# First layer's ELU residual sum moved from Vector to GpSimd, with the ELU constant folded into the last layer's beta2 row

A Trainium2 kernel in raw Bass, reviewed for correctness before it was run.

## The reference

~~~python
import numpy as np
import jax
import jax.numpy as jnp
def _softmax(x, axis=-1):
    return jax.nn.softmax(x, axis=axis)
def _gelu(x):
    return jax.nn.gelu(x, approximate=True)
def _silu(x):
    return jax.nn.silu(x)
def _sigmoid(x):
    return jax.nn.sigmoid(x)
def _layernorm(x, axis=-1, eps=1e-05):
    m = jnp.mean(x, axis=axis, keepdims=True)
    v = jnp.var(x, axis=axis, keepdims=True)
    return (x - m) / jnp.sqrt(v + eps)
def _scatter_add(tgt, idx, src, axis=0):
    return tgt.at[idx].add(src)
def _segment_sum(src, seg, n):
    return jax.ops.segment_sum(src, seg, n)
kernel_name = 'mk_adj_preln_d2_adj_r2_726514'
def setup_inputs(seed: int=0):
    np.random.seed(seed)
    _w = jnp.asarray
    def _rec_inputs():
        import jax
        import jax.numpy as jnp
        _gk = jax.random.key(seed)
        x = 7.22e-05 + 1 * jax.random.normal(jax.random.fold_in(_gk, 1), (128, 128, 256), jnp.float32)
        _w = (1.0 + jnp.arange(128, dtype=jnp.float32)) ** (-0.5)
        _w = _w / _w.mean()
        _pij = jnp.clip(0.03125 * _w[:, None] * _w[None, :], 0.0, 1.0)
        _a = jax.random.uniform(jax.random.fold_in(_gk, 2), (128, 128, 128)) < _pij
        adj = _a.astype(jnp.int32)
        return (x, adj)
    x, adj = _rec_inputs()
    def _L0_gnn_setup():
        import jax, jax.numpy as jnp
        import numpy as np
        ALPHA = 0.2
        NEG_INF = -1000000000.0
        key = jax.random.key(seed)
        k1, k2, k3, k4 = jax.random.split(key, 4)
        B, N, IN, OUT = (8, 1024, 256, 32)
        graph_input = jax.random.normal(k1, (B, N, IN), dtype=jnp.float32)
        adj = jax.random.randint(k2, (B, N, N), 0, 2, dtype=jnp.int32)
        W_fc = jax.random.normal(k3, (OUT, IN), dtype=jnp.float32) * (1.0 / np.sqrt(IN))
        W_attn = jax.random.normal(k4, (1, 2 * OUT), dtype=jnp.float32) * (1.0 / np.sqrt(2 * OUT))
        return {'graph_input': graph_input, 'adj': adj, 'W_fc': W_fc, 'W_attn': W_attn}
    _L0_gnn_all = _L0_gnn_setup()
    _L0_gnn_in = {k: v for k, v in _L0_gnn_all.items() if k in ('W_fc', 'W_attn')}
    del _L0_gnn_all
    def _L1_gnn_setup():
        import jax, jax.numpy as jnp
        import numpy as np
        L = 3
        D = 256
        B, N = (8, 512)
        EPS = 1e-05
        def layernorm(x, gamma, beta):
            mu = jnp.mean(x, axis=-1, keepdims=True)
            var = jnp.var(x, axis=-1, keepdims=True)
            return (x - mu) * jax.lax.rsqrt(var + EPS) * gamma + beta
        key = jax.random.key(seed)
        ks = jax.random.split(key, 12)
        s = 1.0 / np.sqrt(D)
        node_features = jax.random.normal(ks[0], (B, N, D), dtype=jnp.float32)
        adjacency_matrix = jax.random.randint(ks[1], (B, N, N), 0, 2, dtype=jnp.int32)
        return {'node_features': node_features, 'adjacency_matrix': adjacency_matrix, 'attn_w': jax.random.normal(ks[2], (L, 2 * D), dtype=jnp.float32) * (1.0 / np.sqrt(2 * D)), 'attn_b': jax.random.normal(ks[3], (L,), dtype=jnp.float32) * 0.01, 'W1': jax.random.normal(ks[4], (L, D, 4 * D), dtype=jnp.float32) * s, 'b1': jnp.zeros((L, 4 * D), dtype=jnp.float32), 'W2': jax.random.normal(ks[5], (L, 4 * D, D), dtype=jnp.float32) * (1.0 / np.sqrt(4 * D)), 'b2': jnp.zeros((L, D), dtype=jnp.float32), 'g1': jnp.ones((L, D), dtype=jnp.float32), 'beta1': jnp.zeros((L, D), dtype=jnp.float32), 'g2': jnp.ones((L, D), dtype=jnp.float32), 'beta2': jnp.zeros((L, D), dtype=jnp.float32)}
    _L1_gnn_all = _L1_gnn_setup()
    _L1_gnn_in = {k: v for k, v in _L1_gnn_all.items() if k in ('attn_w', 'attn_b', 'W1', 'b1', 'W2', 'b2', 'g1', 'beta1', 'g2', 'beta2')}
    del _L1_gnn_all
    return {'x': x, 'adj': adj, 'L0_gnn_W_fc': _L0_gnn_in['W_fc'], 'L0_gnn_W_attn': _L0_gnn_in['W_attn'], 'L1_gnn_attn_w': _L1_gnn_in['attn_w'], 'L1_gnn_attn_b': _L1_gnn_in['attn_b'], 'L1_gnn_W1': _L1_gnn_in['W1'], 'L1_gnn_b1': _L1_gnn_in['b1'], 'L1_gnn_W2': _L1_gnn_in['W2'], 'L1_gnn_b2': _L1_gnn_in['b2'], 'L1_gnn_g1': _L1_gnn_in['g1'], 'L1_gnn_beta1': _L1_gnn_in['beta1'], 'L1_gnn_g2': _L1_gnn_in['g2'], 'L1_gnn_beta2': _L1_gnn_in['beta2']}
def reference(x, adj, L0_gnn_W_fc, L0_gnn_W_attn, L1_gnn_attn_w, L1_gnn_attn_b, L1_gnn_W1, L1_gnn_b1, L1_gnn_W2, L1_gnn_b2, L1_gnn_g1, L1_gnn_beta1, L1_gnn_g2, L1_gnn_beta2):
    import jax
    import jax.numpy as jnp
    def _L0_gnn_ref(graph_input, adj, W_fc, W_attn):
        import jax, jax.numpy as jnp
        import numpy as np
        ALPHA = 0.2
        NEG_INF = -1000000000.0
        h = jnp.einsum('bni,oi->bno', graph_input, W_fc)
        out_dim = W_fc.shape[0]
        a1 = W_attn[0, :out_dim]
        a2 = W_attn[0, out_dim:]
        f1 = jnp.einsum('bno,o->bn', h, a1)
        f2 = jnp.einsum('bno,o->bn', h, a2)
        scores = jax.nn.leaky_relu(f1[:, :, None] + f2[:, None, :], negative_slope=ALPHA)
        scores = jnp.where(adj == 0, NEG_INF, scores)
        attn = jax.nn.softmax(scores, axis=2)
        h_prime = jnp.einsum('bnm,bmi->bni', attn, graph_input)
        return jax.nn.elu(h_prime)
    def _L1_gnn_ref(node_features, adjacency_matrix, attn_w, attn_b, W1, b1, W2, b2, g1, beta1, g2, beta2):
        import jax, jax.numpy as jnp
        import numpy as np
        L = 3
        D = 256
        B, N = (8, 512)
        EPS = 1e-05
        def layernorm(x, gamma, beta):
            mu = jnp.mean(x, axis=-1, keepdims=True)
            var = jnp.var(x, axis=-1, keepdims=True)
            return (x - mu) * jax.lax.rsqrt(var + EPS) * gamma + beta
        n = adjacency_matrix.shape[-1]
        mask = adjacency_matrix.astype(jnp.float32) + jnp.eye(n, dtype=jnp.float32) > 0
        x = node_features
        d = x.shape[-1]
        for l in range(attn_w.shape[0]):
            si = x @ attn_w[l, :d]
            sj = x @ attn_w[l, d:]
            scores = si[:, :, None] + sj[:, None, :] + attn_b[l]
            scores = jnp.where(scores >= 0, scores, 0.2 * scores)
            scores = jnp.where(mask, scores, -jnp.inf)
            attn = jax.nn.softmax(scores, axis=-1)
            agg = jnp.einsum('bij,bjd->bid', attn, x)
            h = layernorm(x + agg, g1[l], beta1[l])
            ff = jax.nn.gelu(h @ W1[l] + b1[l], approximate=False) @ W2[l] + b2[l]
            x = layernorm(h + ff, g2[l], beta2[l])
        return x
    h = jnp.maximum(_layernorm(x, axis=-1), 0.0)
    x = x + _L0_gnn_ref(h, adj, L0_gnn_W_fc, L0_gnn_W_attn)
    h = jnp.maximum(_layernorm(x, axis=-1), 0.0)
    x = x + _L1_gnn_ref(h, adj, L1_gnn_attn_w, L1_gnn_attn_b, L1_gnn_W1, L1_gnn_b1, L1_gnn_W2, L1_gnn_b2, L1_gnn_g1, L1_gnn_beta1, L1_gnn_g2, L1_gnn_beta2)
    return x
_drawn_inputs = setup_inputs
def setup_inputs(seed=0):
    import zlib
    import numpy as np
    out = dict(_drawn_inputs(seed))
    spreads = {'L1_gnn_b1': (0.0, 0.1),
     'L1_gnn_b2': (0.0, 0.1),
     'L1_gnn_g1': (1.0, 0.2),
     'L1_gnn_beta1': (0.0, 0.1),
     'L1_gnn_g2': (1.0, 0.2),
     'L1_gnn_beta2': (0.0, 0.1)}
    factors = {'L1_gnn_attn_b': 64.0}
    for name, (base, spread) in spreads.items():
        noise = np.random.default_rng([zlib.crc32(name.encode()), seed]).standard_normal(out[name].shape)
        drawn = base * np.exp(spread * noise) if base else spread * noise
        out[name] = jnp.asarray(drawn.astype(out[name].dtype))
    for name, factor in factors.items():
        out[name] = (out[name] * factor).astype(out[name].dtype)
    return out
~~~

## The kernel before

This version passed the check below.

Parts that the change does not touch are left out, as marked.

~~~python
from contextlib import ExitStack
import concourse.bass as bass
from concourse import mybir
ALU = mybir.AluOpType
ACT = mybir.ActivationFunctionType
AX = mybir.AxisListType.X
F32 = mybir.dt.float32
F32R = mybir.dt.float32r
BF16 = mybir.dt.bfloat16
I32 = mybir.dt.int32
P = 128
T = 4
EPS = 1e-5
SLOPE = 0.2
BIG = 2.0 ** 100
class Step:
    def __init__(self, s, off=0, off0=0):
        self.s, self.off, self.off0 = s, off, off0
    def nth(self, unit, per=1, j=None):
        return unit * per + (per if j is None else j) + self.off * per
    def nth0(self, group, per=1, j=None):
        return group * per + (per if j is None else j) + self.off0 * per
def build(nc, x, adj, w_fc, w_attn0, attn_w, attn_b, w1, b1, w2, b2, g1, beta1, g2, beta2, out):
    B, N, D = x.shape
    L = w1.shape[0]
    F = w1.shape[2]
    O = w_fc.shape[0]
    K1 = D // P
    C = F // P
    G = B // T
    CH = 8
    PER = L * CH
    FILL = 7
    U = L * G
    assert N == P and K1 == 2 and C == 8 and L == 3 and G % CH == 0
    def layer(n):
        return n % PER // CH
    def group(n):
        return n // PER * CH + n % CH
    x_u = x.rearrange("(g t) n d -> g n t d", t=T)
    adj_u = adj.rearrange("(g t) n m -> g n t m", t=T)
    out_u = out.rearrange("(g t) n d -> g n t d", t=T)
    xs_u = nc.dram_tensor("x_scratch", (L * G, P, T, D), F32, kind="Internal").ap()
    r_u = nc.dram_tensor("r_scratch", (G, P, T, D), F32, kind="Internal").ap()
    m_u = nc.dram_tensor("m_scratch", (G, P, T, P // 2), I32, kind="Internal").ap()
    ctx = ExitStack()
    with ctx:
        def sb(name, shape, dt=F32):
            return ctx.enter_context(nc.sbuf_tensor(name, shape, dt))
        def sem(name):
            return ctx.enter_context(nc.semaphore(name))
# ... lines 52 to 58 left out
        g2_row = sb("g2_row", [P, L, D])
        beta2_row = sb("beta2_row", [P, L, D])
        aw_row = sb("aw_row", [P, L, 2 * D])
        ab_col = sb("ab_col", [P, L])
# ... lines 63 to 103 left out
        h0 = [sb(f"h0_{i}", [P, T, D]) for i in range(2)]
        elu_r = sb("elu_r", [P, T, D])
        et0 = sb("et0", [P, T, P])
        e0 = sb("e0", [P, T, P])
# ... lines 108 to 123 left out
        HC = C // 2
        raw1 = [xb, [ub, vb]]
        raw2 = [hb, [xo, elu_r]]
        bank = [ctx.enter_context(nc.psum_tensor(f"bank{i}", [P, 512], F32)) for i in range(4)]
        ps_y = bank[2:4]
        turn = [0, 2, 3, 1, 2, 0, 3, 1]
        ps_s = ctx.enter_context(nc.psum_tensor("ps_s", [P, T * P], F32))
        ps_s0 = ctx.enter_context(nc.psum_tensor("ps_s0", [P, T * P], F32))
        ps_u = [ctx.enter_context(nc.psum_tensor(f"ps_u{i}", [P, 512], F32)) for i in range(2)]
# ... lines 133 to 150 left out
        xin_in = sem("xin_in")
        xr_in = sem("xr_in")
        r_out = sem("r_out")
        masks_sum = sem("masks_sum")
# ... lines 155 to 202 left out
        elu_parts = sem("elu_parts")
        elu_sum = sem("elu_sum")
        x1_ready = sem("x1_ready")
        st3_ready = sem("st3_ready")
        mv3_ready = sem("mv3_ready")
# ... lines 208 to 219 left out
        def early_step(v):
            return v - FILL if v < CH else 2 + L * (v - CH)
        stage_of = {early_step(v) + j: {} for v in range(G) for j in range(4)}
        for v in range(G):
# ... lines 224 to 233 left out
        XO_IDLE = 5
        def ahead(v):
            return v > CH
        def only_middle(s):
            return middle(s) is not None and early(s) is None and late(s) is None
        def residual_x(v):
            return xin[1] if v < CH else xin[0]
        def made(v):
            return xo if v < XO_IDLE else xin[1] if v < CH else h0[v % 2]
        def low_done(eng, st, s, c):
            eng.wait_ge(g_lo_ready, st.nth(s, C, c + 1))
# ... lines 245 to 248 left out
        def steps(eng, body, rest, s_rest):
            for s in range(-FILL, PER):
                if s == s_rest:
                    rest()
                body(Step(s))
            n = G // CH - 2
            with eng.Fori(0, n) as i:
                i = nc.s_assert_within(i, 0, n - 1, skip_runtime_bounds_check_because="the loop ends before n")
                for s in range(PER, 2 * PER):
                    body(Step(s, i * PER, i * CH))
            for s in range(U - PER, U + 2):
                body(Step(s))
        def by_graph(eng, dst, src, other, op):
            for t in range(T):
                ins = eng.tensor_tensor(dst[:, t, :], src[:, t, :], other(t), op)
            return ins
        def affine(eng, st, u):
            l = layer(u)
            last = l == L - 1
            eng.wait_ge(z2_ready, st.nth(u))
            by_graph(eng, xo, xo, lambda t: g2_row[:, l, :], ALU.mult).then_inc(xo_scaled, 1)
            eng.wait_ge(xo_scaled, st.nth(u))
            by_graph(eng, xo, xo, lambda t: beta2_row[:, l, :], ALU.add).then_inc(xo_shifted if last else xo_ready, 1)
        def residual(eng, st, u):
            if layer(u) == L - 1:
                eng.wait_ge(xo_shifted, st.nth0(group(u)))
                eng.wait_ge(r_in, 16 * st.nth0(group(u)))
                by_graph(eng, xo, xo, lambda t: xin[1][:, t, :], ALU.add).then_inc(xo_ready, 1)
        block = ctx.enter_context(nc.Block())
        @block.sync
        def _(sp):
# ... lines 280 to 300 left out
            def rest():
# ... lines 302 to 309 left out
                sp.dma_start(g2_row[:, :, :], spread(g2)).then_inc(rows_in, 16)
                sp.dma_start(beta2_row[:, :, :], spread(beta2)).then_inc(rows_in, 16)
            raw_weights(0)
            raw_weights(1)
            def body(st):
                s = st.s
                v0, v1, v2, v3 = early(s), middle(s), late(s), end(s)
                if v3 is not None and v3 < CH:
                    sp.wait_ge(x1_ready, st.nth0(v3))
                    sp.dma_start(pick(r_u, st, v3), elu_r[:, :, :]).then_inc(r_out, 16)
                if v0 is not None and not ahead(v0):
                    if v0:
                        sp.wait_ge(h0_ready, st.nth0(v0 - 1))
                    sp.dma_start(xin[0][:, :, :], pick(x_u, st, v0)).then_inc(xin_in, 16)
                if v2 is not None and v2 <= XO_IDLE:
                    if v2:
                        sp.wait_ge(x1_ready, st.nth0(v2 - 1))
                    sp.dma_start(xin[1][:, :, :], pick(x_u, st, v2)).then_inc(xr_in, 16)
                if s == -3:
                    sp.wait_ge(w_hi_ready, 2 * K1 * L)
                    sp.wait_ge(w_ready, 2 * K1 * L)
                    sp.wait_ge(b1_ps, L)
                if live(s + 3):
                    if live(s + 2):
                        sp.wait_ge(scores_ready, st.nth(s + 2))
                    sp.dma_start(m1[(s + 3) % 2][:, :, :].bitcast(I32), pick(m_u, st, group(s + 3))).then_inc(m_in, 16)
                    if layer(s + 3) == 0 and (group(s + 3) < CH or group(s + 3) == G - 1):
                        sp.wait_ge(h_out, 16 * st.nth0(group(s + 3)))
                    if live(s + 1):
# ... lines 339 to 341 left out
                if live(s - 2):
                    if s >= PER and live(s + 4) and layer(s + 4) == 0 and group(s + 4) % CH == CH - 1:
                        sp.wait_ge(h_out, 16 * st.nth0(group(s + 4)))
                    sp.wait_ge(xo_ready, st.nth(s - 2))
# ... lines 346 to 355 left out
                if v3 is not None:
# ... lines 357 to 359 left out
                    sp.dma_start(pick(xs_u, st, v3), made(v3)[:, :, :]).then_inc(h_out, 16)
                if v2 is not None and XO_IDLE < v2 < CH:
                    sp.wait_ge(h_out, 16 * st.nth0(v2 - 1))
                    sp.dma_start(xin[1][:, :, :], pick(x_u, st, v2)).then_inc(xr_in, 16)
                if v1 is not None:
                    sp.wait_ge(masks_ready, st.nth0(v1))
                    sp.dma_start(pick(m_u, st, v1), m_new[:, :, :].bitcast(I32)).then_inc(m_out, 16)
                if v2 is not None and v2 >= CH:
                    sp.wait_ge(x1_ready, st.nth0(v2))
                    sp.dma_start(pick(r_u, st, v2), elu_r[:, :, :]).then_inc(r_out, 16)
                v = early(s + 1)
                if v is not None and ahead(v):
# ... lines 372 to 378 left out
        def _(pe):
# ... lines 380 to 411 left out
            def body(st):
# ... lines 413 to 450 left out
                if live(s + 1):
                    pe.wait_ge(et_ready, st.nth(s + 1))
                    if late(s - 1) is not None:
                        pe.wait_ge(elu_sum, st.nth0(late(s - 1)))
                    if live(s):
                        pe.wait_ge(zt_lo_ready, st.nth(s))
# ... lines 457 to 485 left out
                if v2 is not None:
# ... lines 487 to 489 left out
                    elif late(s - 1) is not None:
                        pe.wait_ge(elu_sum, st.nth0(late(s - 1)))
                    aggregate(et0, h0[v2 % 2], agg0_done)
                second(2)
# ... lines 494 to 496 left out
                second(3)
            steps(pe, body, lambda: bias_shift(2), -FILL + 2)
        @block.scalar
        def _(act):
# ... lines 501 to 522 left out
            def body(st):
                s = st.s
                v0, v1, v2, v3 = early(s), middle(s), late(s), end(s)
                def turned0():
                    if v2 is not None:
                        act.wait_ge(et0_ps, st.nth0(v2))
                        if v2:
                            act.wait_ge(agg0_done, st.nth0(v2 - 1, T))
                        act.activation(et0.rearrange("p t m -> p (t m)"), ps_s0[:, :], ACT.Copy).then_inc(et0_ready, 1)
                if live(s):
                    for c in range(C):
                        act.wait_ge(ff1_done, st.nth(s, C, c + 1))
                        block_in = bank[turn[c]][:, :]
                        bias = b1_eff[:, layer(s), c:c + 1]
                        act.activation(g_hi[:, c, :], block_in, ACT.Gelu, bias=bias).then_inc(g_hi_ready, 1)
                        act.wait_ge(g_hi_ready, st.nth(s, C, c + 1))
                        act.activation(block_in, block_in, ACT.Gelu, bias=bias).then_inc(gelu_done, 1)
                        if c == 1:
                            turned0()
                else:
                    turned0()
                if live(s + 1):
                    act.wait_ge(zt_ps, st.nth(s + 1))
                    for k in range(K1):
                        act.activation(zt_hi[:, k, :], ps_u[k][:, :], ACT.Copy).then_inc(zt_hi_ready, 1)
                if live(s + 2):
                    act.wait_ge(cc_ready, st.nth(s + 2))
                    exps(e1, ps_s, cc).then_inc(e12_ready, 1)
                if v1 is not None:
                    act.wait_ge(cc0_ready, st.nth0(v1))
                    if v1:
                        act.wait_ge(et0_ps, st.nth0(v1 - 1))
                    exps(e0, ps_s0, cc0).then_inc(e12_0_ready, 1)
                if v0 is not None:
                    act.wait_ge(nm4_ready, st.nth0(v0))
                    if v0 >= 2:
                        act.wait_ge(agg0_done, st.nth0(v0 - 2, T))
                    if v0 >= CH + 2:
                        act.wait_ge(h_out, 16 * st.nth0(v0 - 2))
                    normed(h0[v0 % 2], xin[0], rs4, nm4, ACT.Relu).then_inc(h0_ready, 1)
                if live(s - 1):
                    act.wait_ge(nm2_ready, st.nth(s - 1))
                    if live(s - 2):
                        act.wait_ge(y_out, 16 * st.nth(s - 2))
                    else:
                        act.wait_ge(h_out, 16 * XO_IDLE)
                    normed(xo, vb, rs2, nm2, ACT.Identity).then_inc(z2_ready, 1)
                if v3 is not None:
                    act.wait_ge(nm3_ready, st.nth0(v3))
                    normed(made(v3), elu_r, rs3, nm3, ACT.Relu).then_inc(x_made, 1)
                if v2 is not None:
                    act.wait_ge(rinv0_ready, st.nth0(v2))
                    if v2:
                        act.wait_ge(r_out, 16 * st.nth0(v2 - 1))
                        act.wait_ge(x_made, st.nth0(v2 - 1))
                    for t in range(T):
                        if t % 2 == 0:
                            act.wait_ge(agg0_done, st.nth0(v2, T, t + 2))
                        src = ps_u[t // 2][:, t % 2 * D:(t % 2 + 1) * D]
                        act.activation(elu_r[:, t, :], src, ACT.Relu, scale=rinv0[:, t:t + 1])
                        a = act.activation(src, src, ACT.Exp, scale=rinv0[:, t:t + 1])
                        if t % 2 == 1:
                            a.then_inc(elu_parts, 1)
                if live(s + 2):
                    act.wait_ge(et_ps, st.nth(s + 2))
                    if live(s + 1):
                        act.wait_ge(agg_done, st.nth(s + 1, T))
                    act.activation(et.rearrange("p t m -> p (t m)"), ps_s[:, :], ACT.Copy).then_inc(et_ready, 1)
            steps(act, body, lambda: high_halves(2), -FILL + 2)
        @block.vector
        def _(dve):
            done = [0]
            def link(ins):
                done[0] += 1
                ins.then_inc(pro, 1)
                dve.wait_ge(pro, done[0])
            link(dve.memset(neg_half[:, :], -0.5))
            dve.wait_ge(const_in, 16 * 5)
            dve.wait_ge(v_ps, 1)
            link(dve.tensor_copy(v_row.rearrange("p a d -> p (a d)"), ps_s[:, :]))
            def low_halves(l):
                dve.wait_ge(w_in[l], 16 * 2 * K1)
                for k in range(K1):
                    dve.wait_ge(w_hi_ready, 2 * (K1 * l + k) + 1)
                    dve.scalar_tensor_tensor(out=w1_lo[:, l, k, :], in0=raw1[l % 2][k].rearrange("p t d -> p (t d)"),
                                             scalar=g1_col[:, l, k:k + 1], in1=w1_hi[:, l, k, :].bitcast(F32),
                                             op0=ALU.mult, op1=ALU.subtract).then_inc(w_ready, 1)
                    dve.wait_ge(w_hi_ready, 2 * (K1 * l + k) + 2)
                    dve.tensor_tensor(w2_lo[:, l, k * HC:(k + 1) * HC, :], raw2[l % 2][k][:, :, :],
                                      w2_hi[:, l, k * HC:(k + 1) * HC, :].bitcast(F32),
                                      ALU.subtract).then_inc(w_ready, 1)
            def biases(l0, l1):
                dve.wait_ge(b1_ps, l1)
                dve.tensor_tensor(b1_eff[:, l0:l1, :].rearrange("p l c -> p (l c)"), bank[0][:, l0 * C:l1 * C],
                                  b1_col[:, l0:l1, :].rearrange("p l c -> p (l c)"), ALU.add).then_inc(b1_ready, 1)
            def rest():
                low_halves(2)
                biases(2, L)
                dve.wait_ge(rows_in, 16 * 7)
                link(dve.tensor_tensor(bb_row[:, :, :], bb_row[:, :, :], xo[:, 0:L, :], ALU.add))
            dve.wait_ge(ident_ready, 3)
            low_halves(0)
            low_halves(1)
            biases(0, 2)
            def branch_biases(nth, u, scores, sm, dot, cols, per_head, steps_sem, ready):
                dve.tensor_reduce(sm[:, 0, :], scores.rearrange("p (t m) -> p t m", t=T), AX, ALU.max)
                if per_head is None:
                    dve.tensor_copy(sm[:, 1, :], dot[:, 0, :]).then_inc(steps_sem, 1)
                else:
                    dve.tensor_scalar(sm[:, 1, :], dot[:, 0, :], per_head, None, ALU.add).then_inc(steps_sem, 1)
                dve.wait_ge(steps_sem, nth(u, 3, 1))
                dve.tensor_tensor(sm[:, 2, :], sm[:, 0, :], sm[:, 1, :], ALU.add).then_inc(steps_sem, 1)
                dve.wait_ge(steps_sem, nth(u, 3, 2))
                dve.scalar_tensor_tensor(out=sm[:, 3, :], in0=sm[:, 2, :], scalar=SLOPE, in1=sm[:, 2, :],
                                         op0=ALU.mult, op1=ALU.max).then_inc(steps_sem, 1)
                dve.wait_ge(steps_sem, nth(u, 3, 3))
                dve.tensor_tensor(cols[:, 0, :], sm[:, 1, :], sm[:, 3, :], ALU.subtract)
                dve.scalar_tensor_tensor(out=cols[:, 1, :], in0=sm[:, 1, :], scalar=SLOPE, in1=sm[:, 3, :],
                                         op0=ALU.mult, op1=ALU.subtract).then_inc(ready, 1)
            def weights(nth, u, e, scores, rs, ri, e12, e_done, r_done):
                dve.wait_ge(e12, nth(u))
                for t in range(T):
                    ins = dve.scalar_tensor_tensor(out=e[:, t, :], in0=e[:, t, :], scalar=1.0,
                                                   in1=scores[:, t * P:(t + 1) * P], op0=ALU.mult, op1=ALU.max,
                                                   accum_out=rs[:, t:t + 1])
                ins.then_inc(e_done, 1)
                dve.wait_ge(e_done, nth(u))
                dve.reciprocal(ri[:, :], rs[:, :]).then_inc(r_done, 1)
            def row_dots(nth, u, dot, rows, vec, ready, graphs=range(T)):
                for t in graphs:
                    for j in range(2):
                        if t:
                            dve.wait_ge(ready, nth(u, 2 * T, 2 * t + j - 1))
                        dve.tensor_tensor_reduce(junk[:, j, :], rows[:, t, :], vec(j), 1.0, 0.0,
                                                 ALU.mult, ALU.add, dot[:, j, t:t + 1]).then_inc(ready, 1)
            def statistics(rows, st_t, ready):
                for t in range(T):
                    ins = dve.bn_stats(st_t[:, t, :], rows[:, t, :])
                ins.then_inc(ready, 1)
            def moments(st_t, mv, mv_ready):
                for t in range(T):
                    ins = dve.bn_aggr(mv[:, t, :], st_t[:, t, :])
                ins.then_inc(mv_ready, 1)
            def variance(nth, u, mv, ve, mv_ready, ve_ready):
                dve.wait_ge(mv_ready, nth(u))
                dve.tensor_scalar(ve[:, :], mv[:, :, 1], EPS, None, ALU.add).then_inc(ve_ready, 1)
            def shift(nth, u, mv, rs, nm, rs_ready, nm_ready):
                dve.wait_ge(rs_ready, nth(u))
                dve.scalar_tensor_tensor(out=nm[:, :], in0=mv[:, :, 0], scalar=-1.0, in1=rs[:, :],
                                         op0=ALU.mult, op1=ALU.mult).then_inc(nm_ready, 1)
            def body(st):
                s = st.s
                v0, v1, v2, v3 = early(s), middle(s), late(s), end(s)
                def g_low(c):
                    if live(s):
                        dve.wait_ge(gelu_done, st.nth(s, C, c + 1))
                        dve.tensor_tensor(g_lo[:, c, :], bank[turn[c]][:, :], g_hi[:, c, :].bitcast(F32),
                                          ALU.subtract).then_inc(g_lo_ready, 1)
                def first_biases():
                    if v1 is not None:
                        dve.wait_ge(scores0_ready, st.nth0(v1))
                        branch_biases(st.nth0, v1, ps_s0, small0, dots0, cc0, None, max0_steps, cc0_ready)
                def mask_sums():
                    if v1 is not None:
                        dve.wait_ge(adj_in, 16 * st.nth0(v1))
                        if v1:
                            dve.wait_ge(m_out, 16 * st.nth0(v1 - 1))
                        dve.tensor_tensor(m_new[:, :, :], adj_i[:, :, :],
                                          eye_i[:, :].unsqueeze(1).to_broadcast((P, T, P)), ALU.add).then_inc(masks_sum, 1)
                def next_dots(graphs):
                    if live(s + 3):
                        if graphs[0] == 0:
                            dve.wait_ge(x_in, 16 * st.nth(s + 3))
                            if live(s + 1):
                                dve.wait_ge(h_scaled, st.nth(s + 1))
                                dve.wait_ge(zt_ps, st.nth(s + 1))
                        l3 = layer(s + 3)
                        row_dots(st.nth, s + 3, dots[(s + 3) % 2], xb[(s + 3) % 2],
                                 lambda j: aw_row[:, l3, j * D:(j + 1) * D], dots_ready, graphs)
                def second_statistics():
                    if live(s - 1):
                        dve.wait_ge(v_done, st.nth(s - 1, 2))
                        statistics(vb, st2, st2_ready)
                        dve.wait_ge(st2_ready, st.nth(s - 1))
                def second_variance():
                    if live(s - 1):
                        moments(st2, mv2, mv2_ready)
                        variance(st.nth, s - 1, mv2, ve2, mv2_ready, ve2_ready)
                if live(s - 1):
                    dve.wait_ge(h_ready, st.nth(s - 1))
                    if live(s - 2):
                        dve.wait_ge(z2_ready, st.nth(s - 2))
                    for r in range(2):
                        dve.wait_ge(ff2_done, st.nth(s - 1, T, 2 * r + 2))
                        dve.tensor_tensor(vb[:, 2 * r:2 * r + 2, :], ps_y[r].rearrange("p (t d) -> p t d", d=D),
                                          hb[(s - 1) % 2][:, 2 * r:2 * r + 2, :], ALU.add).then_inc(v_done, 1)
                g_low(0)
                if live(s + 1):
                    dve.wait_ge(rinv_ready, st.nth(s + 1))
                    if live(s):
                        dve.wait_ge(h_ready, st.nth(s))
                        dve.wait_ge(zt_ps, st.nth(s))
                    if live(s + 2):
                        dve.wait_ge(dots_ready, st.nth(s + 2, 2 * T))
                    if early(s - 1) is not None:
                        dve.wait_ge(dots0_ready, st.nth0(early(s - 1), 2 * T))
                    for t in range(T):
                        if t % 2 == 0:
                            dve.wait_ge(agg_done, st.nth(s + 1, T, t + 2))
                        ins = dve.scalar_tensor_tensor(
                            out=ub[:, t, :], in0=ps_u[t // 2][:, t % 2 * D:(t % 2 + 1) * D],
                            scalar=rinv[:, t:t + 1], in1=xb[(s + 1) % 2][:, t, :], op0=ALU.mult, op1=ALU.add)
                    ins.then_inc(u_done, 1)
                    dve.wait_ge(u_done, st.nth(s + 1))
                    statistics(ub, st1, st1_ready)
                    dve.wait_ge(st1_ready, st.nth(s + 1))
                g_low(1)
                if live(s + 1):
                    if not live(s):
                        dve.tensor_copy(spare[:, 2:2 + T], neg_half[:, :])
                    moments(st1, mv1, mv1_ready)
                    variance(st.nth, s + 1, mv1, ve1, mv1_ready, ve1_ready)
                if live(s + 2):
                    dve.wait_ge(scores_ready, st.nth(s + 2))
                    if live(s + 1):
                        dve.wait_ge(e12_ready, st.nth(s + 1))
                    l2 = layer(s + 2)
                    branch_biases(st.nth, s + 2, ps_s, small, dots[s % 2], cc, ab_col[:, l2:l2 + 1], max_steps, cc_ready)
                g_low(2)
                if live(s + 1):
                    dve.wait_ge(rs1_ready, st.nth(s + 1))
                    for t in range(T):
                        ins = dve.tensor_scalar(ub[:, t, :], ub[:, t, :], mv1[:, t, 0:1], rs1[:, t:t + 1],
                                                ALU.subtract, ALU.mult)
                    ins.then_inc(z_ready, 1)
                g_low(3)
                if v0 is not None:
                    dve.wait_ge(xin_in, 16 * st.nth0(v0))
                    statistics(xin[0], st4, st4_ready)
                    dve.wait_ge(st4_ready, st.nth0(v0))
                g_low(4)
                g_low(5)
                second_statistics()
                g_low(6)
                second_variance()
                g_low(7)
                if v0 is not None:
                    if not live(s):
                        dve.tensor_copy(spare[:, 2:2 + T], neg_half[:, :])
                    moments(st4, mv4, mv4_ready)
                    variance(st.nth0, v0, mv4, ve4, mv4_ready, ve4_ready)
                mask_sums()
                if live(s + 1):
                    for k in range(K1):
                        dve.wait_ge(zt_hi_ready, st.nth(s + 1, K1, k + 1))
                        ins = dve.tensor_tensor(zt_lo[:, k, :], ps_u[k][:, :], zt_hi[:, k, :].bitcast(F32),
                                                ALU.subtract)
                    ins.then_inc(zt_lo_ready, 1)
                if v0 is not None:
                    shift(st.nth0, v0, mv4, rs4, nm4, rs4_ready, nm4_ready)
                if live(s - 1):
                    shift(st.nth, s - 1, mv2, rs2, nm2, rs2_ready, nm2_ready)
                if only_middle(s):
                    first_biases()
                next_dots(range(T // 2))
                if v3 is not None:
                    dve.wait_ge(x1_ready, st.nth0(v3))
                    statistics(elu_r, st3, st3_ready)
                    dve.wait_ge(st3_ready, st.nth0(v3))
                    dve.tensor_copy(spare[:, 2:2 + T], neg_half[:, :])
                    moments(st3, mv3, mv3_ready)
                    variance(st.nth0, v3, mv3, ve3, mv3_ready, ve3_ready)
                if live(s + 2):
                    weights(st.nth, s + 2, e1, ps_s, rsum, rinv, e12_ready, e_ready, rinv_ready)
                if v3 is not None:
                    shift(st.nth0, v3, mv3, rs3, nm3, rs3_ready, nm3_ready)
                if not only_middle(s):
                    first_biases()
                next_dots(range(T // 2, T))
                if v2 is not None:
                    for r in range(2):
                        dve.wait_ge(elu_parts, st.nth0(v2, 2, r + 1))
                        rows = elu_r[:, 2 * r:2 * r + 2, :].rearrange("p t d -> p (t d)")
                        ins = dve.scalar_tensor_tensor(out=rows, in0=ps_u[r][:, :], scalar=1.0, in1=rows,
                                                       op0=ALU.min, op1=ALU.add)
                    ins.then_inc(elu_sum, 1)
                    dve.wait_ge(elu_sum, st.nth0(v2))
                    if v2 < CH:
                        dve.wait_ge(xr_in, 16 * st.nth0(v2))
                    dve.scalar_tensor_tensor(out=elu_r.rearrange("p t d -> p (t d)"),
                                             in0=elu_r.rearrange("p t d -> p (t d)"), scalar=-1.0,
                                             in1=residual_x(v2).rearrange("p t d -> p (t d)"),
                                             op0=ALU.add, op1=ALU.add).then_inc(x1_ready, 1)
                if v1 is not None:
                    weights(st.nth0, v1, e0, ps_s0, rsum0, rinv0, e12_0_ready, e0_ready, rinv0_ready)
                if v0 is not None:
                    dve.wait_ge(h0_ready, st.nth0(v0))
                    if live(s + 3):
                        dve.wait_ge(dots_ready, st.nth(s + 3, 2 * T))
                    row_dots(st.nth0, v0, dots0, h0[v0 % 2], lambda j: v_row[:, j, :], dots0_ready)
                if s - 2 == U - 1:
                    affine(dve, st, s - 2)
                    residual(dve, st, s - 2)
            steps(dve, body, rest, -FILL + 2)
        @block.gpsimd
        def _(pool):
            pool.memset(ident[:, :], 0.0).then_inc(zeroed, 1)
            pool.memset(ident_b[:, :], 0.0).then_inc(zeroed, 1)
            pool.wait_ge(zeroed, 2)
            for m in (ident, ident_b):
                pool.affine_select(out=m[:, :], in_=m[:, :], compare_op=ALU.not_equal, fill=1.0, base=0,
                                   pattern=[[-1, P]], channel_multiplier=1).then_inc(ident_ready, 1)
            pool.wait_ge(ident_ready, 2)
            pool.tensor_copy(eye_i[:, :], ident[:, :]).then_inc(ident_ready, 1)
            pool.wait_ge(ident_ready, 3)
            pool.wait_ge(pro, 1)
            def take_waits(j):
                pool.tensor_tensor(spare[:, j:j + 1], neg_half[:, 0:1], neg_half[:, 0:1], ALU.mult)
            def inverse_root(nth, u, ve, rs, ve_ready, rs_ready):
                pool.wait_ge(ve_ready, nth(u))
                pool.tensor_tensor(rs[:, :], ve[:, :], neg_half[:, :], ALU.pow).then_inc(rs_ready, 1)
            def body(st):
                s = st.s
                v0, v1, v2, v3 = early(s), middle(s), late(s), end(s)
                if live(s + 1):
                    inverse_root(st.nth, s + 1, ve1, rs1, ve1_ready, rs1_ready)
                if live(s + 1):
                    l = layer(s + 1)
                    pool.wait_ge(z_ready, st.nth(s + 1))
                    if live(s - 1):
                        pool.wait_ge(v_done, st.nth(s - 1, 2))
                    h = hb[(s + 1) % 2]
                    by_graph(pool, h, ub, lambda t: g1_row[:, l, :], ALU.mult).then_inc(h_scaled, 1)
                    pool.wait_ge(h_scaled, st.nth(s + 1))
                    by_graph(pool, h, h, lambda t: bb_row[:, l, :], ALU.add).then_inc(h_ready, 1)
                if live(s - 1):
                    inverse_root(st.nth, s - 1, ve2, rs2, ve2_ready, rs2_ready)
                if v0 is not None:
                    inverse_root(st.nth0, v0, ve4, rs4, ve4_ready, rs4_ready)
                if v3 is not None:
                    inverse_root(st.nth0, v3, ve3, rs3, ve3_ready, rs3_ready)
                if v1 is not None:
                    pool.wait_ge(masks_sum, st.nth0(v1))
                    take_waits(1)
                    pool.tensor_scalar(m_new[:, :, :], m_new[:, :, :], 0.0, -BIG,
                                       ALU.is_le, ALU.mult).then_inc(masks_ready, 1)
                if v0 is not None:
                    pool.wait_ge(adj_in, 16 * st.nth0(v0))
                    if v0:
                        pool.wait_ge(scores0_ready, st.nth0(v0 - 1))
                    take_waits(0)
                    pool.tensor_scalar(m0[:, :, :], adj_i[:, :, :], 0.0, -BIG,
                                       ALU.is_equal, ALU.mult).then_inc(masks0_ready, 1)
                if live(s - 1) and s - 1 < U - 1:
                    if live(s + 3):
                        pool.wait_ge(dots_ready, st.nth(s + 3, 2 * T))
                    if v0 is not None:
                        pool.wait_ge(dots0_ready, st.nth0(v0, 2 * T))
                    if v2 is not None:
                        pool.wait_ge(x1_ready, st.nth0(v2))
                    affine(pool, st, s - 1)
                    residual(pool, st, s - 1)
            steps(pool, body, lambda: None, -FILL + 1)
_INS = ["x", "adj", "L0_gnn_W_fc", "L0_gnn_W_attn", "L1_gnn_attn_w", "L1_gnn_attn_b", "L1_gnn_W1", "L1_gnn_b1",
        "L1_gnn_W2", "L1_gnn_b2", "L1_gnn_g1", "L1_gnn_beta1", "L1_gnn_g2", "L1_gnn_beta2"]
def kernel(**inputs):
    import numpy as np
    import concourse.bacc as bacc
    from concourse import mybir as mb
    from concourse.bass_utils import run_bass_kernel_spmd
    nc = bacc.Bacc("TRN2", target_bir_lowering=False, num_devices=1, dynamic_dma_scratch_size=1024)
    arrays, args = {}, []
    for name in _INS:
        a = np.ascontiguousarray(inputs[name])
        arrays[f"in_{name}"] = a
        args.append(nc.dram_tensor(f"in_{name}", a.shape, mb.dt.from_np(a.dtype), kind="ExternalInput").ap())
    out = nc.dram_tensor("out", inputs["x"].shape, mb.dt.float32, kind="ExternalOutput").ap()
    build(nc, *args, out)
    r = run_bass_kernel_spmd(nc, [arrays], core_ids=[0])
    return r.results[0]["out"]
~~~

## The change

The change takes a full-width pass off the Vector engine. The sum of the ELU and the residual x now runs on GpSimd as four per-graph adds, placed after the mask work and before the affine. The ELU's −1 is no longer applied there, so `elu_r` and the `r_u` scratch hold x1 + 1. The following layernorm is blind to that shift, and subtracting 1 once from `beta2_row[:, L - 1, :]` removes it from the output.

~~~diff
--- before.py
+++ after.py
@@ -619,8 +619,9 @@
                 low_halves(2)
                 biases(2, L)
                 dve.wait_ge(rows_in, 16 * 7)
                 link(dve.tensor_tensor(bb_row[:, :, :], bb_row[:, :, :], xo[:, 0:L, :], ALU.add))
+                link(dve.tensor_scalar(beta2_row[:, L - 1, :], beta2_row[:, L - 1, :], -1.0, None, ALU.add))
             dve.wait_ge(ident_ready, 3)
             low_halves(0)
             low_halves(1)
             biases(0, 2)
@@ -805,15 +806,8 @@
                         rows = elu_r[:, 2 * r:2 * r + 2, :].rearrange("p t d -> p (t d)")
                         ins = dve.scalar_tensor_tensor(out=rows, in0=ps_u[r][:, :], scalar=1.0, in1=rows,
                                                        op0=ALU.min, op1=ALU.add)
                     ins.then_inc(elu_sum, 1)
-                    dve.wait_ge(elu_sum, st.nth0(v2))
-                    if v2 < CH:
-                        dve.wait_ge(xr_in, 16 * st.nth0(v2))
-                    dve.scalar_tensor_tensor(out=elu_r.rearrange("p t d -> p (t d)"),
-                                             in0=elu_r.rearrange("p t d -> p (t d)"), scalar=-1.0,
-                                             in1=residual_x(v2).rearrange("p t d -> p (t d)"),
-                                             op0=ALU.add, op1=ALU.add).then_inc(x1_ready, 1)
                 if v1 is not None:
                     weights(st.nth0, v1, e0, ps_s0, rsum0, rinv0, e12_0_ready, e0_ready, rinv0_ready)
                 if v0 is not None:
                     dve.wait_ge(h0_ready, st.nth0(v0))
@@ -872,15 +866,19 @@
                         pool.wait_ge(scores0_ready, st.nth0(v0 - 1))
                     take_waits(0)
                     pool.tensor_scalar(m0[:, :, :], adj_i[:, :, :], 0.0, -BIG,
                                        ALU.is_equal, ALU.mult).then_inc(masks0_ready, 1)
+                if v2 is not None:
+                    pool.wait_ge(elu_sum, st.nth0(v2))
+                    if v2 < CH:
+                        pool.wait_ge(xr_in, 16 * st.nth0(v2))
+                    take_waits(1)
+                    by_graph(pool, elu_r, elu_r, lambda t: residual_x(v2)[:, t, :], ALU.add).then_inc(x1_ready, 1)
                 if live(s - 1) and s - 1 < U - 1:
                     if live(s + 3):
                         pool.wait_ge(dots_ready, st.nth(s + 3, 2 * T))
                     if v0 is not None:
                         pool.wait_ge(dots0_ready, st.nth0(v0, 2 * T))
-                    if v2 is not None:
-                        pool.wait_ge(x1_ready, st.nth0(v2))
                     affine(pool, st, s - 1)
                     residual(pool, st, s - 1)
             steps(pool, body, lambda: None, -FILL + 1)
 _INS = ["x", "adj", "L0_gnn_W_fc", "L0_gnn_W_attn", "L1_gnn_attn_w", "L1_gnn_attn_b", "L1_gnn_W1", "L1_gnn_b1",
~~~

## The check

The check is the build for the chip, then a run in the instruction-level simulator with its race detector on. The run must end, and the outputs must be finite and agree with the reference within bounds. The ways it can end:

A. it passes
B. a data race: two accesses to the same memory (SBUF, PSUM or DRAM) that nothing orders, a PSUM bank conflict among them
C. a semaphore race: a wait that different increments can meet, or an increment or clear that is not ordered with a wait and can change what the wait sees
D. deadlock or hang: instructions wait on each other for ever, whether the build finds the cycle, the simulator stops, or the run times out
E. NaN or inf turns up in an output or on the way
F. wrong values: finite, but they differ from the reference by more than the check allows
G. a read of memory that was never written or still holds another tile's data, or an access out of bounds
H. the build refuses the kernel: no space, an operand or instruction that the hardware rules do not allow, or a check of the builder such as low-precision accumulation
I. the chip stops the program with an error

## The review, before the run

**Numerics.** `elu_r` becomes relu + min(exp, 1) + x, which is x1 + 1. Statistics and `normed(made(v3), elu_r, ...)` subtract the mean, so h is unchanged. The final residual adds r = x1 + 1 to z·g2 + (beta2 − 1), which is right. Layers 0 and 1 keep their beta2. Rounding cost is about 1e-7.

**`beta2_row`.** DVE edits it after `rows_in` reaches 16*7, and `link` makes DVE wait for the edit. Pool's first read follows `z2_ready`, which descends from later DVE work. The extra `pro` increment comes last, so lower thresholds keep their meaning. Safe.

**`elu_r`.** The chain is ACT Relu, DVE min/add (`elu_sum`), Pool add (`x1_ready`), then the SP store, DVE statistics and ACT normalisation. ACT's next write waits for `r_out` and `x_made` of v2−1. Safe.

**`xin`.** Pool now reads `xin[1]` for v < 8. SP reloads it only after `x1_ready` of v−1, or after `h_out` of v−1, which descends from it. For v ≥ 8 Pool reads `xin[0]`, and SP waits for `x1_ready` of v2 just before its look-ahead load. Safe.

**Counts.** `by_graph(...).then_inc(x1_ready, 1)` gives one increment per group, as before. `xr_in` rises by 16 per early group and only Pool waits on it. Loop offsets use `nth0` as elsewhere.

**Deadlock.** `elu_sum` of v2 in step s needs Pool work only up to the rs3, mask and m0 work of step s, all issued before the new wait. Pool already waited for `x1_ready` before the affine in live steps. The early steps add no cycle.

**Removed DVE self-wait on `elu_sum`.** The `rinv0` rewrite in `weights(v1)` is still behind both `elu_parts` waits. `junk` keeps its own waits.

**`spare`, least trusted.** `take_waits(1)` writes `spare[:, 1:2]`. It had one call site, the v1 mask block; the new v2 block writes the same column.

On Vector and GpSimd the kernel treats two writes by one engine as needing a semaphore:
- `row_dots` waits for `2 * t + j - 1` increments, exactly the previous writer of `junk[:, j, :]`.
- DVE waits for its own `dots_ready` before the v0 dots, for which `junk` is the only visible reason.
- The two old `take_waits` sites use different columns.

The old reuses were ordered. Column 1 went through `masks_ready`, `m_out`, `masks_sum`. Column 0 went through `masks0_ready` and `scores0_ready`. The Trainium skill's GPSIMD Engine Reference says completion gates only what waits on the semaphore and does not hold back the next Pool instruction.

In the steady state v1 and v2 fall in successive steps. Pool's `rs1_ready`, DVE's wait on it and then `elu_sum` order the two writes. From v2 to the next v1, `x1_ready` and then `ve3_ready` order them.

In the prologue both fall in one step: middle(s) = s+6 and late(s) = s+5 for s = −5..1. For s ≤ 0 the intervening `adj_in` wait for v0 might order them, if the unseen adj load follows `masks_ready`.

At s = 1, v1 = 7, v2 = 6 and v0 is None, so that wait is absent. Pool issues `take_waits(1)`, the `m_new` scalar op that increments `masks_ready`, waits for `elu_sum` of 6 and `xr_in` of 6, then `take_waits(1)` again.

The first write's completion shows only through `masks_ready` of 7. SP waits for that after it has issued `xr_in` for 6. DVE's mask sum waits for `adj_in` of 7 and `m_out` of 6. Nothing visible leading to `elu_sum` of 6 waits for `masks_ready` of 7. The two writes to `spare[:, 1:2]` therefore have program order only.

The value is the same and nothing uses it, so only the race detector would object. The remaining doubt is whether it objects to two writes on GpSimd. The care taken over `junk` and the column argument suggests that it does. A column of its own would remove the question.

Chances: A 33, B 56, C 2, D 3, E 1, F 2, G 1, H 2, I 0.

Forecast: B

## The result

The version failed with a data race.

~~~text
RaceCondition: Single-core race (core 0)
WRITE(spare) without proper synchronization with prior op WRITE(spare) which is Pool instruction #20, but this WRITE is only synchronized with Pool instructions through #19.
Prior Instruction I-31686 :  PL TensorTensor wait:S[masks_sum]>=2 out=[dt.float32@spare_set+1:[[6, 128], [1, 1]]] in=[dt.float32@neg_half_set:[[4, 128], [1, 1]], dt.float32@neg_half_set:[[4, 128], [1, 1]]] op=AluOpType.mult 
Current Instruction I-31694 :  PL TensorTensor wait:S[xr_in]>=16 out=[dt.float32@spare_set+1:[[6, 128], [1, 1]]] in=[dt.float32@neg_half_set:[[4, 128], [1, 1]], dt.float32@neg_half_set:[[4, 128], [1, 1]]] op=AluOpType.mult 
~~~

## The repair

A later version passed the same check. Against the failing version:

~~~diff
--- before.py
+++ after.py
@@ -865,19 +865,18 @@
                     if v0:
                         pool.wait_ge(scores0_ready, st.nth0(v0 - 1))
                     take_waits(0)
                     pool.tensor_scalar(m0[:, :, :], adj_i[:, :, :], 0.0, -BIG,
                                        ALU.is_equal, ALU.mult).then_inc(masks0_ready, 1)
                 if v2 is not None:
                     pool.wait_ge(elu_sum, st.nth0(v2))
                     if v2 < CH:
                         pool.wait_ge(xr_in, 16 * st.nth0(v2))
-                    take_waits(1)
                     by_graph(pool, elu_r, elu_r, lambda t: residual_x(v2)[:, t, :], ALU.add).then_inc(x1_ready, 1)
                 if live(s - 1) and s - 1 < U - 1:
                     if live(s + 3):
                         pool.wait_ge(dots_ready, st.nth(s + 3, 2 * T))
                     if v0 is not None:
                         pool.wait_ge(dots0_ready, st.nth0(v0, 2 * T))
                     affine(pool, st, s - 1)
                     residual(pool, st, s - 1)
             steps(pool, body, lambda: None, -FILL + 1)
~~~

## Why

**The lines.** The change adds a third caller of `take_waits`, in the new v2 block:

`take_waits(1)`
`by_graph(pool, elu_r, elu_r, lambda t: residual_x(v2)[:, t, :], ALU.add).then_inc(x1_ready, 1)`

`take_waits(j)` is a Pool `tensor_tensor` that writes `spare[:, j:j + 1]` and increments no semaphore. The v1 block already used column 1, before the `m_new` scalar op. The v0 block uses column 0. The change therefore gives column 1 a second writer on Pool.

**Which trip.** With `off0` at 0, `nth0(v)` is v + 1. The prior instruction waits for `S[masks_sum]>=2`, so it is the v1 call with v1 = 1. The current one waits for `S[xr_in]>=16`, which is `16 * st.nth0(v2)` with v2 = 0.

`early_step(v)` is v − 7 for v < `CH`. Counting middle as one step after early and late as two, as the review does, both calls fall in s = −5. There v0 = 2. This is the first step in which both blocks run.

**Order of events on Pool at s = −5.**
1. `pool.wait_ge(masks_sum, ...)`, then `take_waits(1)` writes column 1.
2. The `m_new` scalar op increments `masks_ready`.
3. The v0 block waits for `adj_in` and `scores0_ready`, then writes column 0 and `m0`.
4. The v2 block waits for `elu_sum` and `xr_in`, then `take_waits(1)` writes column 1 again.

The first write could show its completion only through a later increment such as `masks_ready`, followed by a wait that descends from it. The detector found no such chain: the second write is "only synchronized with Pool instructions through #19", and the prior write is #20. The wait on `xr_in` and the others in between do not reach it. Program order on Pool did not count as ordering for these two writes.

**Why the old callers passed.** Each column had one caller. For column 1, SP waits for `masks_ready` before the store that increments `m_out`. DVE waits for `m_out` before the next `masks_sum`, and Pool waits for `masks_sum`. For column 0 the link visible in the print is `masks0_ready` and then Pool's `scores0_ready` wait for the previous group; the PE lines that would join them are left out.

**The repair.** It deletes one line, the new `take_waits(1)`. The two waits stay in front of the adds, so the moved sum is still guarded by `elu_sum` and `xr_in`. Column 1 is back to one caller and its old chain. This cures the reported race, because the second write no longer exists.

The `beta2_row` edit, the removed DVE pass, the `x1_ready` increment from Pool and the dropped Pool wait on `x1_ready` are unchanged in the version that passed. None of them is at fault under this check.

**Not settled.** One report is printed, so whether s = −4 to 1 would also have been reported is not shown. A separate column of `spare` for the new call might also pass (not run). The adj load that feeds `adj_in` is among the lines left out; the report shows only that waiting for it did not order the two writes.

## On a chip

Probably no harm: both writes store the same product of `neg_half` with itself, and no printed line reads column 1 of `spare`. The Trainium skill's GPSIMD Engine Reference also has each core serve its own 16 partitions of every instruction and start the next after finishing its share. This rests on the printed code and that page; no chip run is shown.

## The review in hindsight

The review forecast B and named the buffer, both call sites and the missing link. The deciding step was to ask what shows that the first `take_waits(1)` has completed, and to find that its completion "shows only through `masks_ready`", with nothing visible leading back from `masks_ready` to `elu_sum`. Comparing this with the waits the kernel already keeps around `junk` gave it the rule that in this kernel two writes to the same bytes by one engine, Vector or GpSimd, need a semaphore.

One detail came out differently. It left s ≤ 0 open with "the intervening `adj_in` wait for v0 might order them" and placed the race at s = 1, with v1 = 7 and v2 = 6. The report names `masks_sum` 2 and `xr_in` 16, which is s = −5, the first step where both blocks run and where v0 = 2 is present. The `adj_in` wait did not order the pair. The review stated this as a condition on lines left out, so the conclusion did not depend on it.

## What to carry to other kernels

When a helper that writes a scratch column gains a new caller, list every caller of that column and find the semaphore chain between each two successive writes, even on one engine and even if nobody reads the value. A dummy compute instruction issued to carry a wait still writes its output, and the race detector counts that write. Check the prologue steps separately: stages that fall in different steps in the steady state can share a step there.
